# Two-layer cross-attention with LoRA-expert and low-rank-mixture feed-forward networks

A Trainium2 kernel in Tile, and a series of changes to it. Each change is traced through the code, then its result is given.

The kernel keeps sixteen 128-by-512 activation tiles `xt[b]` in SBUF and takes them through two layers, each a cross-attention and a feed-forward part, in four groups of four. TensorE writes PSUM tiles from three pools (`mm` four slots, `tr` two, `acc` two), VectorE and ScalarE evacuate them, GpSimd does some elementwise work, and DMAs load weights and move blocks for transposes. In the second layer a loop over steps `s` calls `score(s)`, then `values` and `project` for `b = s - AHEAD`, and `take` pops further units from the list `fill` when their due step has come. Tile derives the waits from the accesses to each tile and hands a tag's slots out in the order in which the code first writes them. The wrappers `matmul` and `transpose` additionally keep the TensorE instructions that the second layer issues through them in code order.

## The inputs

The reference program's inputs, by name, type and shape:

~~~text
x: float32 [16, 128, 512]
ctx_512: float32 [16, 128, 128]
g_xattn: float32 [2]
g_ffn: float32 [2]
L0_xattn_Wq: float32 [2048, 512]
L0_xattn_w_kc_q: float32 [16, 128, 384]
L0_xattn_w_kc_kv: float32 [16, 128, 128]
L0_xattn_W_qr: float32 [16, 384, 64]
L0_xattn_W_kr: float32 [16, 128, 64]
L0_xattn_Wo: float32 [512, 2048]
L0_ffn_Wr: float32 [512, 8]
L0_ffn_br: float32 [8]
L0_ffn_W1: float32 [512, 2048]
L0_ffn_b1: float32 [2048]
L0_ffn_W2: float32 [2048, 512]
L0_ffn_b2: float32 [512]
L0_ffn_A1: float32 [8, 16, 512]
L0_ffn_B1: float32 [8, 2048, 16]
L0_ffn_A2: float32 [8, 16, 2048]
L0_ffn_B2: float32 [8, 512, 16]
L1_xattn_Wq: float32 [512, 512]
L1_xattn_Wkv_expand: float32 [1024, 128]
L1_xattn_Wout: float32 [512, 512]
L1_ffn_U: float32 [8, 512, 64]
L1_ffn_V: float32 [8, 64, 512]
L1_ffn_W1: float32 [512, 512]
L1_ffn_b1: float32 [512]
L1_ffn_W2: float32 [512, 8]
L1_ffn_b2: float32 [8]
~~~

## The kernel

This version passes the check below.

~~~python
from contextlib import ExitStack
import concourse.bass as bass
import concourse.tile as tile
from concourse import mybir
from concourse.bass import ts
from concourse.masks import make_causal_mask, make_identity
from concourse._compat import with_exitstack
F32 = mybir.dt.float32
AF = mybir.ActivationFunctionType
ALU = mybir.AluOpType
AX = mybir.AxisListType
PSUM = bass.MemoryType.PSUM
P = 128
NB = 16
D = 512
ND = D // P
GB = 4
NG = NB // GB
GT = GB * P
H = 16
NPAIR = H // 2
R = 64
QC = 3
FF = 2048
NF = FF // P
E = 8
ER = 16
LORA_SCALE = 2.0
HD = 32
K2 = 8
BK = 32
NK = P // BK
AHEAD = 2
R2 = 64
EPS = 1e-5
MASKED = -3.4028234663852886e38
@with_exitstack
def kernel_body(
    ctx: ExitStack,
    tc: tile.TileContext,
    x, kvc, g_x, g_f,
    wq, wcqT, wqr, wckv, woT, wkr, sin_t, cos_t,
    f_wr, f_br, f_w1, f_b1, f_w2, f_b2, f_a1T, f_b1T, f_a2T, f_b2T,
    a_wqT, a_wkvT, a_woT,
    m_vT, m_uT, m_w1, m_b1, m_w2, m_b2,
    out,
):
    nc = tc.nc
    const = ctx.enter_context(tc.tile_pool(name="const", bufs=1))
    xp = ctx.enter_context(tc.tile_pool(name="xp", bufs=1))
    wp = ctx.enter_context(tc.tile_pool(name="wp", bufs=1))
    lnp = ctx.enter_context(tc.tile_pool(name="lnp", bufs=2))
    ps_mm = ctx.enter_context(tc.tile_pool(name="ps_mm", bufs=4, space=PSUM))
    ps_tr = ctx.enter_context(tc.tile_pool(name="ps_tr", bufs=2, space=PSUM))
    ps_acc = ctx.enter_context(tc.tile_pool(name="ps_acc", bufs=2, space=PSUM))
    def mm_tile(name):
        return ps_mm.tile([P, 512], F32, tag="mm", name=name)
    def tr_tile(name):
        return ps_tr.tile([P, 512], F32, tag="tr", name=name)
    def acc_tile(name):
        return ps_acc.tile([P, 512], F32, tag="acc", name=name)
    flip = [0]
    def evacuate(dst, src):
        flip[0] ^= 1
        if flip[0]:
            nc.vector.tensor_copy(dst, src)
        else:
            nc.scalar.copy(dst, src)
    ident = const.tile([P, P], F32, name="ident")
    make_identity(nc, ident)
    causal = const.tile([P, P], F32, name="causal")
    make_causal_mask(nc, causal, mask_val=MASKED)
    eps_t = const.tile([P, 1], F32, name="eps_t")
    nc.gpsimd.memset(eps_t, EPS)
    order = const.tile([P, E], F32, name="order")
    for e in range(E):
        nc.gpsimd.memset(order[:, e : e + 1], float(E - e))
    xt = []
    for b in range(NB):
        t = xp.tile([P, D], F32, tag=f"x{b}", name=f"x{b}")
        xt.append(t)
    gates = const.tile([P, 4], F32, name="gates")
    gate_x = [gates[:, i : i + 1] for i in range(2)]
    gate_f = [gates[:, 2 + i : 3 + i] for i in range(2)]
    wkr_sb = wp.tile([P, H * R], F32, tag="w4", name="wkr_sb")
    fq = wp.tile([P, ND, H * R], F32, tag="w16", name="fq")
    fo = wp.tile([P, H, D], F32, tag="w32a", name="fo")
    wr_sb = const.tile([P, ND, E], F32, name="wr_sb")
    br_sb = const.tile([P, E], F32, name="br_sb")
    bias1_sb = const.tile([P, NF], F32, name="bias1_sb")
    mw2_sb = const.tile([P, ND, BK], F32, name="mw2_sb")
    nc.gpsimd.memset(mw2_sb, 0.0)
    mb1_sb = const.tile([P, ND], F32, name="mb1_sb")
    mb2_sb = const.tile([P, K2], F32, name="mb2_sb")
    def layernorm_T(layer, g):
        n = f"{layer}_{g}"
        xnT = lnp.tile([P, ND, GT], F32, tag="xnT", name=f"xnT_{n}", bufs=1)
        mv = lnp.tile([P, GB, 2], F32, tag="mv", name=f"mv_{n}")
        for i in range(GB):
            st = lnp.tile([P, 6], F32, tag="st", name=f"st_{n}_{i}")
            nc.vector.bn_stats(st, xt[g * GB + i])
            nc.vector.bn_aggr(mv[:, i, :], st)
        rstd = lnp.tile([P, GB], F32, tag="rstd", name=f"rstd_{n}")
        nc.scalar.activation(rstd, mv[:, :, 1], AF.Sqrt, bias=eps_t)
        nc.vector.reciprocal(rstd, rstd)
        for i in range(GB):
            xn = lnp.tile([P, D], F32, tag="xn", name=f"xn_{n}_{i}")
            nc.vector.tensor_scalar(
                xn, xt[g * GB + i], mv[:, i, 0:1], rstd[:, i : i + 1],
                ALU.subtract, ALU.mult,
            )
            tr = tr_tile(f"xtr_{n}_{i}")
            for c in range(ND):
                nc.tensor.transpose(tr[:, ts(c, P)], xn[:, ts(c, P)], ident)
            evacuate(xnT[:, :, ts(i, P)], tr.rearrange("p (c t) -> p c t", t=P))
        return xnT
    def matmul(*args, **kw):
        tc.keep_in_program_order(nc.tensor.matmul(*args, **kw))
    def transpose(*args):
        tc.keep_in_program_order(nc.tensor.transpose(*args))
    def residual(b, ps, gate):
        nc.vector.scalar_tensor_tensor(xt[b], ps, gate, xt[b], ALU.mult, ALU.add)
    def exp_normalised(small, src, dst, n):
        nmx = small.tile([P, 4], F32, tag="nmx", name=f"nmx_{n}")
        nc.vector.tensor_reduce(
            nmx, src.rearrange("p (i l) -> p i l", l=P), AX.X, ALU.max, negate=True
        )
        den = small.tile([P, 4], F32, tag="den", name=f"den_{n}")
        for i in range(4):
            nc.scalar.activation(
                dst[:, ts(i, P)], src[:, ts(i, P)], AF.Exp,
                bias=nmx[:, i : i + 1], accum_out=den[:, i : i + 1],
            )
        rden = small.tile([P, 4], F32, tag="rden", name=f"rden_{n}")
        nc.vector.reciprocal(rden, den)
        d3 = dst.rearrange("p (i l) -> p i l", l=P)
        nc.gpsimd.tensor_tensor(
            d3, d3, rden.unsqueeze(2).to_broadcast([P, 4, P]), ALU.mult
        )
    with tc.tile_pool(name="a0", bufs=2) as ap, tc.tile_pool(name="a0s", bufs=3) as sp:
        cos_sb = ap.tile([P, P], F32, name="cos_sb", bufs=1)
        sin_sb = ap.tile([P, P], F32, name="sin_sb", bufs=1)
        def load_kv(g):
            kv = ap.tile([P, GB, P], F32, tag="kv", name=f"kv_{g}", bufs=1)
            nc.sync.dma_start(
                out=kv, in_=kvc[g * GB : (g + 1) * GB].rearrange("b l d -> l b d")
            )
            return kv
        def rope(g, kv):
            kvr = ap.tile([P, GB, P], F32, tag="kvr", name=f"kvr_{g}", bufs=1)
            rot = ap.tile([P, GB, P], F32, tag="e", name=f"rot_{g}", bufs=3)
            half = P // 2
            cos_b = cos_sb.unsqueeze(1).to_broadcast([P, GB, P])
            nc.gpsimd.tensor_tensor(kvr, kv, cos_b, ALU.mult)
            for lo, hi in ((0, half), (half, 0)):
                nc.gpsimd.tensor_tensor(
                    rot[:, :, lo : lo + half], kv[:, :, hi : hi + half],
                    sin_sb[:, lo : lo + half].unsqueeze(1).to_broadcast([P, GB, half]),
                    ALU.mult,
                )
            nc.gpsimd.tensor_tensor(
                kvr[:, :, :half], kvr[:, :, :half], rot[:, :, :half], ALU.subtract
            )
            nc.gpsimd.tensor_tensor(
                kvr[:, :, half:], kvr[:, :, half:], rot[:, :, half:], ALU.add
            )
            tr = tr_tile(f"kvtr_{g}")
            for i in range(GB):
                nc.tensor.transpose(tr[:, ts(i, P)], kvr[:, i, :], ident)
            kvT = ap.tile([P, GT], F32, tag="kv", name=f"kvT_{g}", bufs=1)
            evacuate(kvT, tr)
            return kvr, kvT
        def key(g, p, kvT):
            k_ps = mm_tile(f"k_ps{g}_{p}")
            nc.tensor.matmul(k_ps, wkr_sb[:, ts(p, P)], kvT, start=True, stop=True)
            k_p = ap.tile([P, GT], F32, tag=f"k{p}", name=f"k_{g}_{p}", bufs=1)
            evacuate(k_p, k_ps)
            return k_p
        def query(g, p, xnT):
            q_ps = mm_tile(f"q_ps{g}_{p}")
            for c in range(ND):
                nc.tensor.matmul(
                    q_ps, fq[:, c, ts(p, P)], xnT[:, c, :],
                    start=(c == 0), stop=(c == ND - 1),
                )
            q_p = ap.tile([P, GT], F32, tag=f"q{p}", name=f"q_{g}_{p}", bufs=1)
            evacuate(q_p, q_ps)
            return q_p
        kvr_0 = kvT_0 = xnT_0 = None
        k_0, q_0 = [], []
        with tc.tile_pool(name="fold", bufs=3, side="right") as fp:
            kv_0 = load_kv(0)
            for b in range(GB):
                nc.scalar.dma_start(out=xt[b], in_=x[b])
            loaded = []
            def load_pair(p):
                wq_p = fp.tile([P, 2, D], F32, tag="wq", name=f"wq_{p}")
                wcq_p = fp.tile([P, 2, QC, P], F32, tag="wcq", name=f"wcq_{p}")
                wqr_p = fp.tile([P, 2, QC, R], F32, tag="wqr", name=f"wqr_{p}")
                hs = slice(2 * p, 2 * p + 2)
                nc.sync.dma_start(
                    out=wcq_p, in_=wcqT[hs].rearrange("h (p c) k -> p h c k", c=QC)
                )
                nc.sync.dma_start(
                    out=wqr_p, in_=wqr[hs].rearrange("h (p c) r -> p h c r", c=QC)
                )
                nc.sync.dma_start(
                    out=wq_p,
                    in_=wq[2 * p * P : (2 * p + 2) * P, :].rearrange("(h p) d -> p h d", p=P),
                )
                loaded.append((wq_p, wcq_p, wqr_p))
            load_pair(0)
            nc.scalar.dma_start(out=cos_sb, in_=cos_t)
            nc.scalar.dma_start(out=sin_sb, in_=sin_t)
            nc.scalar.dma_start(out=wkr_sb, in_=wkr)
            nc.scalar.dma_start(out=gates[:, 0:2], in_=g_x.partition_broadcast(P))
            nc.scalar.dma_start(out=gates[:, 2:4], in_=g_f.partition_broadcast(P))
            nc.scalar.activation(gates, gates, AF.Tanh)
            def fold_first(p):
                _, wcq_p, wqr_p = loaded[p]
                m_sb = fp.tile([P, 2, R], F32, tag="m", name=f"m_{p}")
                for j in range(2):
                    m_ps = mm_tile(f"m_ps{p}_{j}")
                    for c in range(QC):
                        nc.tensor.matmul(
                            m_ps[:, : 2 * R], wcq_p[:, j, c, :], wqr_p[:, :, c, :],
                            start=(c == 0), stop=(c == QC - 1),
                        )
                    nc.vector.tensor_copy(m_sb[:, j, :], m_ps[:, ts(j, R)])
                return m_sb
            def fold_second(p, m_sb):
                wq_p = loaded[p][0]
                for j in range(2):
                    f_ps = mm_tile(f"f_ps{p}_{j}")
                    for c in range(ND):
                        nc.tensor.matmul(
                            f_ps[:, ts(c, P)], wq_p[:, j, ts(c, P)], m_sb,
                            start=True, stop=True,
                        )
                    nc.scalar.copy(
                        fq[:, :, ts(2 * p + j, R)],
                        f_ps.rearrange("p (c r) -> p c r", r=P)[:, :, ts(j, R)],
                    )
            for p in range(1, 3):
                load_pair(p)
            m_next = fold_first(0)
            kvr_0, kvT_0 = rope(0, kv_0)
            for p in range(NPAIR):
                m_now = m_next
                if p + 3 < NPAIR:
                    load_pair(p + 3)
                if p + 1 < NPAIR:
                    m_next = fold_first(p + 1)
                fold_second(p, m_now)
                k_0.append(key(0, p, kvT_0))
                if p == 0:
                    xnT_0 = layernorm_T("a0", 0)
                q_0.append(query(0, p, xnT_0))
            for p in range(NPAIR):
                wckv_p = fp.tile([P, 2, P], F32, tag="wckv", name=f"wckv_{p}", bufs=4)
                nc.sync.dma_start(
                    out=wckv_p, in_=wckv[2 * p : 2 * p + 2].rearrange("h k d -> k h d")
                )
                wo_p = fp.tile([P, 2, D], F32, tag="wo", name=f"wo_{p}", bufs=4)
                nc.sync.dma_start(
                    out=wo_p,
                    in_=woT[2 * p * P : (2 * p + 2) * P, :].rearrange("(h p) d -> p h d", p=P),
                )
                for j in range(2):
                    o_ps = mm_tile(f"o_ps{p}_{j}")
                    nc.tensor.matmul(
                        o_ps, wckv_p[:, j, :], wo_p[:, j, :], start=True, stop=True
                    )
                    evacuate(fo[:, 2 * p + j, :], o_ps)
        for b in range(GB, NB):
            nc.scalar.dma_start(out=xt[b], in_=x[b])
        wf_pool = tc.tile_pool(name="wf", bufs=1, side="right")
        wf = wf_pool.__enter__()
        w1_sb = wf.tile([P, ND, FF], F32, tag="w1_sb", name="w1_sb")
        nc.sync.dma_start(out=w1_sb, in_=f_w1.rearrange("(c p) f -> p c f", p=P))
        a1_sb = wf.tile([P, ND, E * ER], F32, name="a1_sb")
        nc.sync.dma_start(out=a1_sb, in_=f_a1T.rearrange("(c p) r -> p c r", p=P))
        b1_sb = wf.tile([P, FF], F32, name="b1_sb")
        nc.sync.dma_start(out=b1_sb, in_=f_b1T)
        a2_sb = wf.tile([P, NF, E * ER], F32, name="a2_sb")
        nc.sync.dma_start(out=a2_sb, in_=f_a2T.rearrange("(c p) r -> p c r", p=P))
        b2_sb = wf.tile([P, D], F32, name="b2_sb")
        nc.sync.dma_start(out=b2_sb, in_=f_b2T)
        nc.sync.dma_start(out=wr_sb, in_=f_wr.rearrange("(c p) e -> p c e", p=P))
        nc.sync.dma_start(out=br_sb, in_=f_br.partition_broadcast(P))
        nc.sync.dma_start(out=bias1_sb, in_=f_b1.rearrange("(c p) -> p c", p=P))
        bias2_sb = wf.tile([P, D], F32, name="bias2_sb")
        nc.sync.dma_start(out=bias2_sb, in_=f_b2.partition_broadcast(P))
        nc.sync.dma_start(out=mw2_sb[:, :, :K2], in_=m_w2.rearrange("(c p) e -> p c e", p=P))
        nc.sync.dma_start(out=mb1_sb, in_=m_b1.rearrange("(c p) -> p c", p=P))
        nc.sync.dma_start(out=mb2_sb, in_=m_b2.partition_broadcast(P))
        for g in range(NG):
            if g == 0:
                kvr, k_r, q_r = kvr_0, k_0, q_0
            else:
                kvr, kvT = rope(g, load_kv(g))
                xnT = layernorm_T("a0", g)
                k_r, q_r = [], []
                for p in range(NPAIR):
                    k_r.append(key(g, p, kvT))
                    q_r.append(query(g, p, xnT))
            def attend(i, hf):
                scores = [mm_tile(f"s_ps{g}_{i}_{hf}_{j}") for j in range(2)]
                for n in range(4):
                    p = 4 * hf + n
                    for j in range(2):
                        rows = slice(j * R, (j + 1) * R)
                        nc.tensor.matmul(
                            scores[j][:, ts(n, P)],
                            q_r[p][rows, ts(i, P)], k_r[p][rows, ts(i, P)],
                            start=True, stop=True,
                        )
                es = []
                for j in range(2):
                    n = f"{g}_{i}_{hf}_{j}"
                    e = ap.tile([P, 4 * P], F32, tag="e", name=f"e_{n}", bufs=3)
                    exp_normalised(sp, scores[j], e, f"a0_{n}")
                    es.append(e)
                return es
            def gather(i, hf, es):
                cx = []
                for j in range(2):
                    n = f"{g}_{i}_{hf}_{j}"
                    tr = tr_tile(f"etr_{n}")
                    for m in range(4):
                        nc.tensor.transpose(tr[:, ts(m, P)], es[j][:, ts(m, P)], ident)
                    eT = ap.tile([P, 4 * P], F32, tag="eT", name=f"eT_{n}")
                    evacuate(eT, tr)
                    c_ps = acc_tile(f"c_ps{n}")
                    nc.tensor.matmul(c_ps, kvr[:, i, :], eT, start=True, stop=True)
                    c_sb = ap.tile(
                        [P, 4 * P], F32, tag=f"c{hf}{j}", name=f"c_{n}", bufs=1
                    )
                    evacuate(c_sb, c_ps)
                    cx.append(c_sb)
                return cx
            steps = [(i, hf) for i in range(GB) for hf in range(2)]
            ahead, cx = attend(*steps[0]), {}
            for s, (i, hf) in enumerate(steps):
                now = ahead
                if s + 1 < len(steps):
                    ahead = attend(*steps[s + 1])
                cx[hf] = gather(i, hf, now)
                if hf == 0:
                    continue
                o_ps = mm_tile(f"y_ps{g}_{i}")
                for h in range(H):
                    nc.tensor.matmul(
                        o_ps, cx[h // 8][h % 2][:, ts(h % 8 // 2, P)], fo[:, h, :],
                        start=(h == 0), stop=(h == H - 1),
                    )
                residual(g * GB + i, o_ps, gate_x[0])
    w2_sb = wp.tile([P, NF, D], F32, tag="w32a", name="w2_sb")
    for s in range(2):
        rows = slice(s * FF // 2, (s + 1) * FF // 2)
        nc.sync.dma_start(
            out=w2_sb[:, s * NF // 2 : (s + 1) * NF // 2, :],
            in_=f_w2[rows].rearrange("(c p) d -> p c d", p=P),
        )
    aqo_sb = wp.tile([P, 2 * ND, D], F32, tag="w16", name="aqo_sb")
    nc.sync.dma_start(out=aqo_sb[:, :ND, :], in_=a_wqT.rearrange("(c p) d -> p c d", p=P))
    nc.sync.dma_start(out=aqo_sb[:, ND:, :], in_=a_woT.rearrange("(c p) d -> p c d", p=P))
    akv_sb = wp.tile([P, 2 * D], F32, tag="w4", name="akv_sb")
    nc.sync.dma_start(out=akv_sb, in_=a_wkvT)
    with tc.tile_pool(name="f0", bufs=1) as fp, tc.tile_pool(name="f0t", bufs=4) as tp, \
            tc.tile_pool(name="f0s", bufs=1) as sp:
        for g in range(NG):
            xnT = layernorm_T("f0", g)
            r_ps = mm_tile(f"r_ps{g}")
            for i in range(GB):
                for c in range(ND):
                    nc.tensor.matmul(
                        r_ps[:, ts(i, E)], xnT[:, c, ts(i, P)], wr_sb[:, c, :],
                        start=(c == 0), stop=(c == ND - 1),
                    )
            def small(name, w=E):
                shape = [P, GB, w] if w > 1 else [P, GB]
                return sp.tile(shape, F32, tag=name, name=f"{name}_{g}")
            def per_token(v):
                return v.unsqueeze(2).to_broadcast([P, GB, E])
            pr = small("pr")
            nc.vector.tensor_tensor(
                pr, r_ps[:, : GB * E].rearrange("p (i e) -> p i e", e=E),
                br_sb.unsqueeze(1).to_broadcast([P, GB, E]), ALU.add,
            )
            top = small("top", 1)
            nc.vector.tensor_reduce(top, pr, AX.X, ALU.max)
            nc.vector.tensor_tensor(pr, pr, per_token(top), ALU.subtract)
            nc.scalar.activation(pr, pr, AF.Exp)
            tot = small("tot", 1)
            nc.vector.tensor_reduce(tot, pr, AX.X, ALU.add)
            nc.vector.reciprocal(tot, tot)
            nc.vector.tensor_tensor(pr, pr, per_token(tot), ALU.mult)
            w_k, sel_k = [], []
            for k in range(2):
                w = small(f"w{k}", 1)
                nc.vector.tensor_reduce(w, pr, AX.X, ALU.max)
                sel = small(f"sel{k}")
                nc.vector.tensor_tensor(sel, pr, per_token(w), ALU.is_equal)
                nc.vector.tensor_tensor(
                    sel, sel, order.unsqueeze(1).to_broadcast([P, GB, E]), ALU.mult
                )
                first = small(f"first{k}", 1)
                nc.vector.tensor_reduce(first, sel, AX.X, ALU.max)
                nc.vector.tensor_tensor(sel, sel, per_token(first), ALU.is_equal)
                if k == 0:
                    nc.vector.scalar_tensor_tensor(pr, sel, -4.0, pr, ALU.mult, ALU.add)
                w_k.append(w)
                sel_k.append(sel)
            wsum = small("wsum", 1)
            nc.vector.tensor_tensor(wsum, w_k[0], w_k[1], ALU.add)
            selT, wT = [], []
            for k in range(2):
                for what, dst in (("sel", selT), ("w", wT)):
                    wide = tp.tile([P, GB * E, ER], F32, tag="t", name=f"{what}x_{g}_{k}")
                    if what == "sel":
                        src = sel_k[k].rearrange("p i e -> p (i e)")
                        nc.gpsimd.tensor_copy(
                            wide, src.unsqueeze(2).to_broadcast([P, GB * E, ER])
                        )
                    else:
                        nc.gpsimd.tensor_copy(
                            wide.rearrange("p (i e) r -> p i (e r)", e=E),
                            w_k[k].unsqueeze(2).to_broadcast([P, GB, P]),
                        )
                    wide = wide.rearrange("p (i e) r -> p i (e r)", e=E)
                    tr = tr_tile(f"{what}tr_{g}_{k}")
                    for i in range(GB):
                        nc.tensor.transpose(tr[:, ts(i, P)], wide[:, i, :], ident)
                    t = fp.tile([P, GT], F32, tag=f"{what}T{k}", name=f"{what}T_{g}_{k}")
                    evacuate(t, tr)
                    dst.append(t)
            t_ps = mm_tile(f"t_ps{g}")
            for c in range(ND):
                nc.tensor.matmul(
                    t_ps, a1_sb[:, c, :], xnT[:, c, :], start=(c == 0), stop=(c == ND - 1)
                )
            t1 = []
            for k in range(2):
                t = fp.tile([P, GT], F32, tag=f"t1_{k}", name=f"t1_{g}_{k}")
                nc.vector.scalar_tensor_tensor(
                    t, t_ps, LORA_SCALE, selT[k], ALU.mult, ALU.mult
                )
                t1.append(t)
            t2_ps = [acc_tile(f"t2_ps{g}_{k}") for k in range(2)]
            mix = []
            def up(f):
                h_ps = mm_tile(f"h_ps{g}_{f}")
                for c in range(ND):
                    nc.tensor.matmul(
                        h_ps, w1_sb[:, c, ts(f, P)], xnT[:, c, :],
                        start=(c == 0), stop=(c == ND - 1),
                    )
                base = tp.tile([P, GT], F32, tag="t", name=f"base_{g}_{f}")
                nc.scalar.activation(
                    base, h_ps, AF.Identity, bias=bias1_sb[:, f : f + 1]
                )
                act = []
                for k in range(2):
                    l_ps = mm_tile(f"l_ps{g}_{f}_{k}")
                    nc.tensor.matmul(
                        l_ps, b1_sb[:, ts(f, P)], t1[k], start=True, stop=True
                    )
                    a = tp.tile([P, GT], F32, tag="t", name=f"a_{g}_{f}_{k}")
                    nc.vector.tensor_tensor(a, l_ps, base, ALU.add)
                    nc.scalar.activation(a, a, AF.Gelu_apprx_tanh)
                    nc.vector.tensor_tensor(a, a, wT[k], ALU.mult)
                    act.append(a)
                m = fp.tile([P, GT], F32, tag=f"mix{f}", name=f"mix_{g}_{f}")
                nc.gpsimd.tensor_tensor(m, act[0], act[1], ALU.add)
                mix.append(m)
                return act
            def adapt(f, act):
                for k in range(2):
                    nc.tensor.matmul(
                        t2_ps[k], a2_sb[:, f, :], act[k],
                        start=(f == 0), stop=(f == NF - 1),
                    )
            for f in range(NF):
                adapt(f, up(f))
            t2 = []
            for k in range(2):
                t = tp.tile([P, GT], F32, tag="t", name=f"t2_{g}_{k}")
                nc.vector.scalar_tensor_tensor(
                    t, t2_ps[k], LORA_SCALE, selT[k], ALU.mult, ALU.mult
                )
                t2.append(t)
            nc.gpsimd.tensor_tensor(t2[0], t2[0], t2[1], ALU.add)
            for i in range(GB):
                y_ps = mm_tile(f"fy_ps{g}_{i}")
                for f in range(NF):
                    nc.tensor.matmul(
                        y_ps, mix[f][:, ts(i, P)], w2_sb[:, f, :],
                        start=(f == 0), stop=False,
                    )
                nc.tensor.matmul(
                    y_ps, t2[0][:, ts(i, P)], b2_sb, start=False, stop=True
                )
                y = tp.tile([P, D], F32, tag="t", name=f"fy_{g}_{i}")
                nc.vector.scalar_tensor_tensor(
                    y, bias2_sb, wsum[:, i : i + 1], y_ps, ALU.mult, ALU.add
                )
                residual(g * GB + i, y, gate_f[0])
    wf_pool.__exit__(None, None, None)
    wm = ctx.enter_context(tc.tile_pool(name="wm", bufs=1, side="right"))
    mw_sb = wm.tile([P, 3 * ND, D], F32, name="mw_sb")
    for i, w in enumerate((m_w1, m_vT, m_uT)):
        nc.sync.dma_start(
            out=mw_sb[:, i * ND : (i + 1) * ND, :], in_=w.rearrange("(c p) d -> p c d", p=P)
        )
    scratch = wp.tile([P, 4, H, P], F32, tag="w32a", name="scratch")
    nc.gpsimd.memset(scratch[:, : AHEAD + 1], 0.0)
    with tc.tile_pool(name="l1", bufs=2) as ap, tc.tile_pool(name="l1s", bufs=3) as sp, \
            tc.tile_pool(name="l1d", bufs=2, space=bass.MemoryType.DRAM) as dp:
        scale = 1.0 / float(HD) ** 0.5
        causal_b = causal.unsqueeze(1).to_broadcast([P, 4, P])
        other = ap.tile([P, H, P], F32, tag="eb", name="other_blocks", bufs=1)
        tokens = {}
        def moments(layer, g):
            mv = tokens.get((layer, g))
            if mv is None:
                mv = sp.tile([P, GB, 2], F32, tag=f"mv_{layer}", name=f"mv_{layer}_{g}")
                tokens[layer, g] = mv
                if layer == "a1":
                    for i in range(GB):
                        moment(layer, g, i)
            return mv
        def moment(layer, g, i):
            st = lnp.tile([P, 6], F32, tag="st", name=f"st_{layer}_{g}_{i}")
            nc.vector.bn_stats(st, xt[g * GB + i])
            nc.vector.bn_aggr(moments(layer, g)[:, i, :], st)
        def deviations(layer, g, mv):
            rstd = sp.tile([P, GB], F32, tag=f"rstd_{layer}", name=f"rstd_{layer}_{g}")
            nc.scalar.activation(rstd, mv[:, :, 1], AF.Sqrt, bias=eps_t)
            nc.vector.reciprocal(rstd, rstd)
            return rstd
        def normal(layer, g, i, mv, rstd):
            xn = lnp.tile([P, D], F32, tag="xn", name=f"xn_{layer}_{g}_{i}")
            nc.vector.tensor_scalar(
                xn, xt[g * GB + i], mv[:, i, 0:1], rstd[:, i : i + 1],
                ALU.subtract, ALU.mult,
            )
            return xn
        def layernorm_T_by_blocks(layer, g):
            n = f"{layer}_{g}"
            xb = ap.tile([P, ND, GB, P], F32, tag="xb", name=f"xb_{n}", bufs=1)
            pool = ap if layer == "a1" else lnp
            xnT = pool.tile([P, ND, GT], F32, tag="xnT", name=f"xnT_{n}", bufs=1)
            mv = moments(layer, g)
            rstd = deviations(layer, g, mv)
            for i in range(GB):
                xn = normal(layer, g, i, mv, rstd)
                nc.vector.transpose(xb[:, :, i, :], xn.rearrange("p (c w) -> p c w", c=ND))
            src = xb.rearrange("p c b (j t) -> p (c b) j t", t=BK)
            dst = xnT.rearrange("p c (b t) -> p (c b) t", t=P)
            for i in range(NK):
                for j in range(NK):
                    nc.sync.dma_start(
                        out=dst[ts(j, BK), :, ts(i, BK)], in_=src[ts(i, BK), :, j, :]
                    )
            return xnT
        kv, kvT, xa, ks, qs = {}, {}, {}, {}, {}
        def prepare(g):
            kv[g] = ap.tile([P, GB, P], F32, tag="kv", name=f"kv1_{g}", bufs=1)
            nc.sync.dma_start(
                out=kv[g], in_=kvc[g * GB : (g + 1) * GB].rearrange("b l d -> l b d")
            )
            xa[g] = layernorm_T_by_blocks("a1", g) if g else layernorm_T("a1", g)
            ks[g], qs[g] = [], []
        def latents(g):
            tr = tr_tile(f"kv1tr_{g}")
            for i in range(GB):
                transpose(tr[:, ts(i, P)], kv[g][:, i, :], ident)
            kvT[g] = ap.tile([P, GT], F32, tag="kvT", name=f"kv1T_{g}", bufs=1)
            evacuate(kvT[g], tr)
        def keys(g, c):
            k_ps = tr_tile(f"k1_ps{g}_{c}")
            matmul(k_ps, akv_sb[:, ts(c, P)], kvT[g], start=True, stop=True)
            k_c = ap.tile([P, GT], F32, tag=f"k{c}", name=f"k1_{g}_{c}", bufs=1)
            evacuate(k_c, k_ps)
            ks[g].append(k_c)
        def queries(g, c):
            q_ps = tr_tile(f"q1_ps{g}_{c}")
            for d in range(ND):
                matmul(
                    q_ps, aqo_sb[:, d, ts(c, P)], xa[g][:, d, :],
                    start=(d == 0), stop=(d == ND - 1),
                )
            q_c = ap.tile([P, GT], F32, tag=f"q{c}", name=f"q1_{g}_{c}")
            evacuate(q_c, q_ps)
            qs[g].append(q_c)
        vs, eTs, oTs = {}, {}, {}
        def score(b):
            g, i = divmod(b, GB)
            v_ps = tr_tile(f"v1_ps{b}")
            matmul(
                v_ps, kvT[g][:, ts(i, P)], akv_sb[:, D:], start=True, stop=True
            )
            vs[b] = ap.tile([P, D], F32, tag="v", name=f"v1_{b}", bufs=AHEAD + 1)
            nc.scalar.copy(vs[b], v_ps)
            scores = [mm_tile(f"s1_ps{b}_{j}") for j in range(4)]
            for jp in range(2):
                for c in range(ND):
                    for j in (2 * jp, 2 * jp + 1):
                        rows = slice(j * HD, (j + 1) * HD)
                        matmul(
                            scores[j][:, ts(c, P)],
                            qs[g][c][rows, ts(i, P)], ks[g][c][rows, ts(i, P)],
                            start=True, stop=True,
                        )
            eb = scratch[:, AHEAD + 1] if b % 2 else other
            eT = eTs[b] = scratch[:, b % (AHEAD + 1)]
            for j in range(4):
                e = ap.tile([P, 4 * P], F32, tag="e", name=f"e1_{b}_{j}", bufs=4)
                nc.vector.scalar_tensor_tensor(
                    e.rearrange("p (c l) -> p c l", l=P),
                    scores[j].rearrange("p (c l) -> p c l", l=P),
                    scale, causal_b, ALU.mult, ALU.add,
                )
                exp_normalised(sp, e, e, f"a1_{b}_{j}")
                nc.vector.transpose(
                    eb[:, 4 * j : 4 * j + 4, :], e.rearrange("p (c l) -> p c l", l=P)
                )
            for q in range(NK):
                for k in range(q + 1):
                    nc.sync.dma_start(
                        out=eT[ts(k, BK), :, ts(q, BK)], in_=eb[ts(q, BK), :, ts(k, BK)]
                    )
        def values(b):
            o_ps = acc_tile(f"o1_ps{b}")
            for c in range(ND):
                for j in range(4):
                    h = 4 * c + j
                    matmul(
                        o_ps[j * HD : (j + 1) * HD, ts(c, P)],
                        vs[b][:, ts(h, HD)], eTs[b][:, 4 * j + c, :],
                        start=True, stop=True,
                    )
            oTs[b] = ap.tile([P, 4 * P], F32, tag="oT", name=f"o1T_{b}", bufs=1)
            nc.scalar.copy(oTs[b], o_ps)
        def project(b):
            y_ps = acc_tile(f"y1_ps{b}")
            for c in range(ND):
                matmul(
                    y_ps, oTs[b][:, ts(c, P)], aqo_sb[:, ND + c, :],
                    start=(c == 0), stop=(c == ND - 1),
                )
            residual(b, y_ps, gate_x[1])
            moment("f1", b // GB, b % GB)
        xf, hs, share, avT = {}, {}, {}, {}
        ready = {"projected": 0, "ranked": GB}
        def advance(what, n):
            ready[what] += n
            g = len(xf)
            if g < NG and ready["projected"] >= GB * (g + 1) and ready["ranked"] >= GB * (g + 1):
                hs[g], avT[g] = [], []
                if g < NG - 1:
                    xf[g] = layernorm_T_by_blocks("f1", g)
                else:
                    mv = moments("f1", g)
                    last.extend((mv, deviations("f1", g, mv)))
                    xf[g] = lnp.tile([P, ND, GT], F32, tag="xnT", name=f"xnT_f1_{g}", bufs=1)
        last = []
        def normalise_last(i):
            g = NG - 1
            xn = normal("f1", g, i, *last)
            tr = tr_tile(f"xtr_f1_{g}_{i}")
            for c in range(ND):
                transpose(tr[:, ts(c, P)], xn[:, ts(c, P)], ident)
            evacuate(xf[g][:, :, ts(i, P)], tr.rearrange("p (c t) -> p c t", t=P))
        def hidden(g, c):
            h_ps = tr_tile(f"h1_ps{g}_{c}")
            for d in range(ND):
                matmul(
                    h_ps, mw_sb[:, d, ts(c, P)], xf[g][:, d, :],
                    start=(d == 0), stop=(d == ND - 1),
                )
            h_c = ap.tile([P, GT], F32, tag=f"h{c}", name=f"h1_{g}_{c}", bufs=1)
            nc.scalar.activation(h_c, h_ps, AF.Relu, bias=mb1_sb[:, c : c + 1])
            hs[g].append(h_c)
        def shares(g):
            l_ps = tr_tile(f"l1_ps{g}")
            for i in range(GB):
                for c in range(ND):
                    matmul(
                        l_ps[ts(i, BK), :P], mw2_sb[:, c, :], hs[g][c][:, ts(i, P)],
                        start=(c == 0), stop=(c == ND - 1),
                    )
            lt = sp.tile([P, NK, BK], F32, tag="lt", name=f"lt_{g}", bufs=1)
            nc.vector.transpose(lt.rearrange("p n k -> p (n k)"), l_ps[:, :P])
            al = lt[:, :, :K2]
            nc.vector.tensor_tensor(
                al, al, mb2_sb.unsqueeze(1).to_broadcast([P, NK, K2]), ALU.add
            )
            red = sp.tile([P, NK], F32, tag="red", name=f"red_{g}")
            red_b = red.unsqueeze(2).to_broadcast([P, NK, K2])
            nc.vector.tensor_reduce(red, al, AX.X, ALU.max)
            nc.vector.tensor_tensor(al, al, red_b, ALU.subtract)
            nc.scalar.activation(al, al, AF.Exp)
            nc.vector.tensor_reduce(red, al, AX.X, ALU.add)
            nc.vector.reciprocal(red, red)
            nc.vector.tensor_tensor(al, al, red_b, ALU.mult)
            ls = sp.tile([P, P], F32, tag="ls", name=f"ls_{g}", bufs=1)
            nc.vector.transpose(ls, lt.rearrange("p n k -> p (n k)"))
            held = dp.tile([K2, GT], F32, tag="held", name=f"held_{g}")
            for i in range(GB):
                nc.sync.dma_start(out=held[:, ts(i, P)], in_=ls[i * BK : i * BK + K2, :])
            share[g] = ap.tile([P, ND, GT], F32, tag="share", name=f"share_{g}", bufs=1)
            pairs = held.rearrange("(c j) t -> j c t", j=2)
            for j in range(2):
                nc.sync.dma_start(
                    out=share[g][ts(j, R2)], in_=pairs[j].partition_broadcast(R2)
                )
        def ranks(g, c):
            v_ps = tr_tile(f"vx_ps{g}_{c}")
            for d in range(ND):
                matmul(
                    v_ps, mw_sb[:, ND + d, ts(c, P)], xf[g][:, d, :],
                    start=(d == 0), stop=(d == ND - 1),
                )
            a = share[g][:, c, :]
            nc.vector.tensor_tensor(a, v_ps, a, ALU.mult)
            avT[g].append(a)
            advance("ranked", 1)
        def mixture(g, i):
            y_ps = acc_tile(f"my_ps{g}_{i}")
            for c in range(ND):
                matmul(
                    y_ps, avT[g][c][:, ts(i, P)], mw_sb[:, 2 * ND + c, :],
                    start=(c == 0), stop=(c == ND - 1),
                )
            b = g * GB + i
            residual(b, y_ps, gate_f[1])
            nc.sync.dma_start(out=out[b], in_=xt[b])
            if g == NG - 2:
                normalise_last(i)
        def prepare_units(g):
            yield 0, lambda: prepare(g)
            for c in range(ND):
                yield 4, lambda c=c: queries(g, c)
        def ffn_units(g):
            for c in range(ND):
                yield 4, lambda c=c: hidden(g, c)
            yield 1, lambda: shares(g)
            for c in range(ND):
                yield 4, lambda c=c: ranks(g, c)
            for i in range(GB):
                yield 4, lambda i=i: mixture(g, i)
        fill = []
        for g in range(1, NG):
            fill += [(GB * g - GB - 1 if g > 1 else 0, n, u) for n, u in prepare_units(g)]
            if g >= 2:
                f = g - 2
                fill += [(GB * f + GB + AHEAD, n, u) for n, u in ffn_units(f)]
        units = list(ffn_units(NG - 2))
        fill += [(NB + AHEAD - 4, n, u) for n, u in units[:-GB]]
        fill += [(NB + AHEAD, n, u) for n, u in units[-GB:]]
        def take(step, matmuls):
            while fill and matmuls > 0 and fill[0][0] <= step:
                _, n, unit = fill.pop(0)
                unit()
                matmuls -= n
        for _, unit in prepare_units(0):
            unit()
        latents(0)
        for c in range(ND):
            keys(0, c)
        for s in range(NB + AHEAD):
            b = s - AHEAD
            if s < NB:
                score(s)
            turn = s < NB - 1 and s % GB == GB - 1
            if turn:
                latents(s // GB + 1)
            take(s, 4)
            if b >= 0:
                values(b)
            if turn:
                for c in range(ND):
                    keys(s // GB + 1, c)
            take(s, 4)
            if b >= 0:
                project(b)
                advance("projected", 1)
            take(s, 5)
        take(NB + AHEAD, 1000)
        for _, unit in ffn_units(NG - 1):
            unit()
def _rope_tables():
    import numpy as np
    inv = np.float32(1.0) / np.power(
        np.float32(10000.0), np.arange(0, P, 2, dtype=np.float32) / np.float32(P)
    )
    freqs = np.arange(P, dtype=np.float32)[:, None] * inv.astype(np.float32)[None, :]
    sin = np.repeat(np.sin(freqs), 2, axis=-1).astype(np.float32)
    cos = np.repeat(np.cos(freqs), 2, axis=-1).astype(np.float32)
    return sin, cos
def kernel(**inputs):
    import numpy as np
    import concourse.bacc as bacc
    from concourse.bass_utils import run_bass_kernel_spmd as run
    a = {k: np.asarray(v) for k, v in inputs.items()}
    sin, cos = _rope_tables()
    arrays = {
        "x": a["x"],
        "kvc": a["ctx_512"],
        "g_x": a["g_xattn"],
        "g_f": a["g_ffn"],
        "wq": a["L0_xattn_Wq"],
        "wcqT": a["L0_xattn_w_kc_q"].transpose(0, 2, 1),
        "wqr": a["L0_xattn_W_qr"],
        "wckv": a["L0_xattn_w_kc_kv"],
        "woT": a["L0_xattn_Wo"].T,
        "wkr": a["L0_xattn_W_kr"].transpose(1, 0, 2).reshape(P, H * R),
        "sin_t": sin,
        "cos_t": cos,
        "f_wr": a["L0_ffn_Wr"],
        "f_br": a["L0_ffn_br"],
        "f_w1": a["L0_ffn_W1"],
        "f_b1": a["L0_ffn_b1"],
        "f_w2": a["L0_ffn_W2"],
        "f_b2": a["L0_ffn_b2"],
        "f_a1T": a["L0_ffn_A1"].reshape(E * ER, D).T,
        "f_b1T": a["L0_ffn_B1"].transpose(0, 2, 1).reshape(E * ER, FF),
        "f_a2T": a["L0_ffn_A2"].reshape(E * ER, FF).T,
        "f_b2T": a["L0_ffn_B2"].transpose(0, 2, 1).reshape(E * ER, D),
        "a_wqT": a["L1_xattn_Wq"].T,
        "a_wkvT": a["L1_xattn_Wkv_expand"].T,
        "a_woT": a["L1_xattn_Wout"].T,
        "m_vT": a["L1_ffn_V"].reshape(K2 * R2, D).T,
        "m_uT": a["L1_ffn_U"].transpose(0, 2, 1).reshape(K2 * R2, D),
        "m_w1": a["L1_ffn_W1"],
        "m_b1": a["L1_ffn_b1"],
        "m_w2": a["L1_ffn_W2"],
        "m_b2": a["L1_ffn_b2"],
    }
    nc = bacc.Bacc("TRN2", target_bir_lowering=False, num_devices=1)
    sent, aps = {}, []
    for name, v in arrays.items():
        v = np.ascontiguousarray(v)
        sent[f"in_{name}"] = v
        aps.append(
            nc.dram_tensor(
                f"in_{name}", v.shape, mybir.dt.from_np(v.dtype), kind="ExternalInput"
            ).ap()
        )
    aps.append(nc.dram_tensor("out_0", (NB, P, D), F32, kind="ExternalOutput").ap())
    with tile.TileContext(nc) as tc:
        kernel_body(tc, *aps)
    r = run(nc, [sent], core_ids=[0])
    return r.results[0]["out_0"]
~~~

## The check

Each version is built for the chip and then run in the instruction-level simulator with its race detector on. The run must end, and the outputs must be finite and agree with the reference within bounds. A version can fail by a data race (a PSUM bank conflict among them), a semaphore race, a deadlock, NaN or inf, wrong values, a read of memory that it has not written, or a refusal by the build. The simulator fills memory that was never written with NaN and refuses most reads of bytes that still belong to an earlier tile. Tile gives a tile its slot at its first write; tiles of one tag take their slots in the order in which the code first writes them, while other ready work may be reordered; a deadlock over slots is found when the kernel is built.

## Change 1, to the kernel above

~~~diff
--- before.py
+++ after.py
@@ -38,7 +38,7 @@
 def kernel_body(
     ctx: ExitStack,
     tc: tile.TileContext,
-    x, kvc, g_x, g_f,
+    x, kvc, kvcT, g_x, g_f,
     wq, wcqT, wqr, wckv, woT, wkr, sin_t, cos_t,
     f_wr, f_br, f_w1, f_b1, f_w2, f_b2, f_a1T, f_b1T, f_a2T, f_b2T,
     a_wqT, a_wkvT, a_woT,
@@ -564,11 +564,12 @@
                         out=dst[ts(j, BK), :, ts(i, BK)], in_=src[ts(i, BK), :, j, :]
                     )
             return xnT
-        kv, kvT, xa, ks, qs = {}, {}, {}, {}, {}
+        kvT, xa, ks, qs = {}, {}, {}, {}
         def prepare(g):
-            kv[g] = ap.tile([P, GB, P], F32, tag="kv", name=f"kv1_{g}", bufs=1)
+            kvT[g] = ap.tile([P, GT], F32, tag="kvT", name=f"kv1T_{g}")
             nc.sync.dma_start(
-                out=kv[g], in_=kvc[g * GB : (g + 1) * GB].rearrange("b l d -> l b d")
+                out=kvT[g].rearrange("d (b l) -> d b l", l=P),
+                in_=kvcT[:, g * GB : (g + 1) * GB, :],
             )
             xa[g] = layernorm_T_by_blocks("a1", g) if g else layernorm_T("a1", g)
             ks[g], qs[g] = [], []
@@ -753,7 +754,7 @@
                 yield 4, lambda i=i: mixture(g, i)
         fill = []
         for g in range(1, NG):
-            fill += [(GB * g - GB - 1 if g > 1 else 0, n, u) for n, u in prepare_units(g)]
+            fill += [(GB * g - GB - 1, n, u) for n, u in prepare_units(g)]
             if g >= 2:
                 f = g - 2
                 fill += [(GB * f + GB + AHEAD, n, u) for n, u in ffn_units(f)]
@@ -767,22 +768,18 @@
                 matmuls -= n
         for _, unit in prepare_units(0):
             unit()
-        latents(0)
         for c in range(ND):
             keys(0, c)
         for s in range(NB + AHEAD):
             b = s - AHEAD
             if s < NB:
                 score(s)
-            turn = s < NB - 1 and s % GB == GB - 1
-            if turn:
-                latents(s // GB + 1)
+            if s < NB - 1 and s % GB == GB - 1:
+                for c in range(ND):
+                    keys(s // GB + 1, c)
             take(s, 4)
             if b >= 0:
                 values(b)
-            if turn:
-                for c in range(ND):
-                    keys(s // GB + 1, c)
             take(s, 4)
             if b >= 0:
                 project(b)
@@ -809,6 +806,7 @@
     arrays = {
         "x": a["x"],
         "kvc": a["ctx_512"],
+        "kvcT": a["ctx_512"].transpose(2, 0, 1),
         "g_x": a["g_xattn"],
         "g_f": a["g_ffn"],
         "wq": a["L0_xattn_Wq"],
~~~

The change loads a host-transposed context straight into a two-slot kvT in prepare, drops the latents calls, moves keys ahead of values, and makes group 1's prepare_units due at step -1. Two things are to be checked: whether each kvT slot is rewritten only after the last keys and score reads of its earlier group, and whether keys(g + 1) rewrites k{c} only after group g's last score.

`kvT[g]` is created without `bufs=`, so it uses the two slots of pool `l1`, and group 2 is the first to reuse one. `prepare_units(2)` is due at step 3. Step 3 calls `score(3)`, the last reader of `kvT[0]`, before its first `take(s, 4)`. `prepare_units(3)` is due at 7 but stands in `fill` behind the thirteen units of `ffn_units(0)`, which start at step 6, so it is taken in step 9, after `score(7)`. For group 1, due steps -1 and 0 both mean the first `take` of step 0. Each reuse therefore waits only for matmuls kept earlier. The loads fall in steps 0, 3 and 9, ahead of `keys` in steps 3, 7 and 11, and `kvcT` is ordered d, b, l, the column order that `ts(i, P)` reads.

`k{c}` has one slot. In step 3 the calls to `keys(1, c)` stand after `score(3)`, whose matmuls are the last reads of group 0's keys and precede them in the kept order. The evacuations thus wait for nothing later, the two `tr` slots keep turning over, and `score(4)` is the first reader. `values(1)`, now behind `keys`, feeds none of this.

Verdict: it passes the check.

Result: the version passed the check.

## Change 2, on top of change 1

~~~diff
--- before.py
+++ after.py
@@ -571,14 +571,8 @@
                 out=kvT[g].rearrange("d (b l) -> d b l", l=P),
                 in_=kvcT[:, g * GB : (g + 1) * GB, :],
             )
-            xa[g] = layernorm_T_by_blocks("a1", g) if g else layernorm_T("a1", g)
+            xa[g] = layernorm_T_by_blocks("a1", g)
             ks[g], qs[g] = [], []
-        def latents(g):
-            tr = tr_tile(f"kv1tr_{g}")
-            for i in range(GB):
-                transpose(tr[:, ts(i, P)], kv[g][:, i, :], ident)
-            kvT[g] = ap.tile([P, GT], F32, tag="kvT", name=f"kv1T_{g}", bufs=1)
-            evacuate(kvT[g], tr)
         def keys(g, c):
             k_ps = tr_tile(f"k1_ps{g}_{c}")
             matmul(k_ps, akv_sb[:, ts(c, P)], kvT[g], start=True, stop=True)
@@ -754,7 +748,7 @@
                 yield 4, lambda i=i: mixture(g, i)
         fill = []
         for g in range(1, NG):
-            fill += [(GB * g - GB - 1, n, u) for n, u in prepare_units(g)]
+            fill += [(-1, n, u) for n, u in prepare_units(g)]
             if g >= 2:
                 f = g - 2
                 fill += [(GB * f + GB + AHEAD, n, u) for n, u in ffn_units(f)]
~~~

The change normalises group 0 with layernorm_T_by_blocks, deletes the uncalled latents, and gives every prepare_units entry in fill a due step of -1. Two things are to be checked: whether xa[0] reaches its queries in the same layout through xb and xnT, and whether each kvT and q{c} slot taken by a later group's prepare_units has its last score read earlier in the kept matmul order.

`nc.vector.transpose` turns each 32 by 32 block of `xn` within itself, into `xb`, and sixteen DMAs carry block `(i, j)` of `xb` to `dst[ts(j, BK), :, ts(i, BK)]`. Row 32j+u, column 32i+v of every 128-column block then holds feature 32j+u of token 32i+v, which is what `queries(0, c)` reads. The one `xnT` slot of `ap` passes on after `queries(0, 3)`. The layout holds.

The takes of 4, 4 and 5 in step 0 consume group 1. With due step -1, step 1 goes on with group 2, after `score(1)` but before `score(2)`. Both slots of `q0` and of `q1` hold groups 0 and 1, and group 0's are read up to `score(3)`. `queries(2, 0)` and `queries(2, 1)` fill the two `tr` slots, and their copies wait for `q0` and `q1`. `queries(2, 2)` needs a third `tr` slot.

Its matmul is kept ahead of those of `score(2)` and `score(3)`, so the reads that would free `q0` and `q1` are never issued, and the circle is closed. The load of `kvT[2]` waits on it too: `kvT[0]` is last read by the `v_ps` matmul of `score(3)`. The build deadlocks.

Verdict: it deadlocks.

Result: the version deadlocked.

~~~text
DeadlockException: Deadlock detected!
Tile kv1T_2_5896 (needed by I-5897, InstDMACopy from kernel.py::570) is waiting for a slot of tag 'kvT' of pool 'l1' (bufs=2); all of that tag's slots are held by kv1T_0_5556, kv1T_1_5734.
Tile q1_2_0_5949 (needed by I-5950, InstTensorCopy from kernel.py::66) is waiting for a slot of tag 'q0' of pool 'l1' (bufs=2); all of that tag's slots are held by q1_0_0_5609, q1_1_0_5787.
Tile q1_ps2_2_5958 (needed by I-5959, InstMatmult from kernel.py::118) is waiting for a slot of tag 'tr' of pool 'ps_tr' (bufs=2); all of that tag's slots are held by q1_ps2_0_5944, q1_ps2_1_5951.
Tile q1_2_1_5956 (needed by I-5957, InstTensorCopy from kernel.py::68) is waiting for a slot of tag 'q1' of pool 'l1' (bufs=2); all of that tag's slots are held by q1_0_1_5616, q1_1_1_5794.
[cut]
~~~

## Change 3, on top of change 1

This one passes the check and is taken as given; some later changes start from it.

~~~diff
--- before.py
+++ after.py
@@ -573,12 +573,6 @@
             )
             xa[g] = layernorm_T_by_blocks("a1", g) if g else layernorm_T("a1", g)
             ks[g], qs[g] = [], []
-        def latents(g):
-            tr = tr_tile(f"kv1tr_{g}")
-            for i in range(GB):
-                transpose(tr[:, ts(i, P)], kv[g][:, i, :], ident)
-            kvT[g] = ap.tile([P, GT], F32, tag="kvT", name=f"kv1T_{g}", bufs=1)
-            evacuate(kvT[g], tr)
         def keys(g, c):
             k_ps = tr_tile(f"k1_ps{g}_{c}")
             matmul(k_ps, akv_sb[:, ts(c, P)], kvT[g], start=True, stop=True)
~~~

## Change 4, on top of change 3

~~~diff
--- before.py
+++ after.py
@@ -114,10 +114,6 @@
                 nc.tensor.transpose(tr[:, ts(c, P)], xn[:, ts(c, P)], ident)
             evacuate(xnT[:, :, ts(i, P)], tr.rearrange("p (c t) -> p c t", t=P))
         return xnT
-    def matmul(*args, **kw):
-        tc.keep_in_program_order(nc.tensor.matmul(*args, **kw))
-    def transpose(*args):
-        tc.keep_in_program_order(nc.tensor.transpose(*args))
     def residual(b, ps, gate):
         nc.vector.scalar_tensor_tensor(xt[b], ps, gate, xt[b], ALU.mult, ALU.add)
     def exp_normalised(small, src, dst, n):
@@ -575,14 +571,14 @@
             ks[g], qs[g] = [], []
         def keys(g, c):
             k_ps = tr_tile(f"k1_ps{g}_{c}")
-            matmul(k_ps, akv_sb[:, ts(c, P)], kvT[g], start=True, stop=True)
+            nc.tensor.matmul(k_ps, akv_sb[:, ts(c, P)], kvT[g], start=True, stop=True)
             k_c = ap.tile([P, GT], F32, tag=f"k{c}", name=f"k1_{g}_{c}", bufs=1)
             evacuate(k_c, k_ps)
             ks[g].append(k_c)
         def queries(g, c):
             q_ps = tr_tile(f"q1_ps{g}_{c}")
             for d in range(ND):
-                matmul(
+                nc.tensor.matmul(
                     q_ps, aqo_sb[:, d, ts(c, P)], xa[g][:, d, :],
                     start=(d == 0), stop=(d == ND - 1),
                 )
@@ -593,7 +589,7 @@
         def score(b):
             g, i = divmod(b, GB)
             v_ps = tr_tile(f"v1_ps{b}")
-            matmul(
+            nc.tensor.matmul(
                 v_ps, kvT[g][:, ts(i, P)], akv_sb[:, D:], start=True, stop=True
             )
             vs[b] = ap.tile([P, D], F32, tag="v", name=f"v1_{b}", bufs=AHEAD + 1)
@@ -603,7 +599,7 @@
                 for c in range(ND):
                     for j in (2 * jp, 2 * jp + 1):
                         rows = slice(j * HD, (j + 1) * HD)
-                        matmul(
+                        nc.tensor.matmul(
                             scores[j][:, ts(c, P)],
                             qs[g][c][rows, ts(i, P)], ks[g][c][rows, ts(i, P)],
                             start=True, stop=True,
@@ -631,7 +627,7 @@
             for c in range(ND):
                 for j in range(4):
                     h = 4 * c + j
-                    matmul(
+                    nc.tensor.matmul(
                         o_ps[j * HD : (j + 1) * HD, ts(c, P)],
                         vs[b][:, ts(h, HD)], eTs[b][:, 4 * j + c, :],
                         start=True, stop=True,
@@ -641,7 +637,7 @@
         def project(b):
             y_ps = acc_tile(f"y1_ps{b}")
             for c in range(ND):
-                matmul(
+                nc.tensor.matmul(
                     y_ps, oTs[b][:, ts(c, P)], aqo_sb[:, ND + c, :],
                     start=(c == 0), stop=(c == ND - 1),
                 )
@@ -666,12 +662,12 @@
             xn = normal("f1", g, i, *last)
             tr = tr_tile(f"xtr_f1_{g}_{i}")
             for c in range(ND):
-                transpose(tr[:, ts(c, P)], xn[:, ts(c, P)], ident)
+                nc.tensor.transpose(tr[:, ts(c, P)], xn[:, ts(c, P)], ident)
             evacuate(xf[g][:, :, ts(i, P)], tr.rearrange("p (c t) -> p c t", t=P))
         def hidden(g, c):
             h_ps = tr_tile(f"h1_ps{g}_{c}")
             for d in range(ND):
-                matmul(
+                nc.tensor.matmul(
                     h_ps, mw_sb[:, d, ts(c, P)], xf[g][:, d, :],
                     start=(d == 0), stop=(d == ND - 1),
                 )
@@ -682,7 +678,7 @@
             l_ps = tr_tile(f"l1_ps{g}")
             for i in range(GB):
                 for c in range(ND):
-                    matmul(
+                    nc.tensor.matmul(
                         l_ps[ts(i, BK), :P], mw2_sb[:, c, :], hs[g][c][:, ts(i, P)],
                         start=(c == 0), stop=(c == ND - 1),
                     )
@@ -714,7 +710,7 @@
         def ranks(g, c):
             v_ps = tr_tile(f"vx_ps{g}_{c}")
             for d in range(ND):
-                matmul(
+                nc.tensor.matmul(
                     v_ps, mw_sb[:, ND + d, ts(c, P)], xf[g][:, d, :],
                     start=(d == 0), stop=(d == ND - 1),
                 )
@@ -725,7 +721,7 @@
         def mixture(g, i):
             y_ps = acc_tile(f"my_ps{g}_{i}")
             for c in range(ND):
-                matmul(
+                nc.tensor.matmul(
                     y_ps, avT[g][c][:, ts(i, P)], mw_sb[:, 2 * ND + c, :],
                     start=(c == 0), stop=(c == ND - 1),
                 )
@@ -748,7 +744,7 @@
                 yield 4, lambda i=i: mixture(g, i)
         fill = []
         for g in range(1, NG):
-            fill += [(GB * g - GB - 1, n, u) for n, u in prepare_units(g)]
+            fill += [(-1, n, u) for n, u in prepare_units(g)]
             if g >= 2:
                 f = g - 2
                 fill += [(GB * f + GB + AHEAD, n, u) for n, u in ffn_units(f)]
@@ -760,28 +756,29 @@
                 _, n, unit = fill.pop(0)
                 unit()
                 matmuls -= n
-        for _, unit in prepare_units(0):
-            unit()
-        for c in range(ND):
-            keys(0, c)
-        for s in range(NB + AHEAD):
-            b = s - AHEAD
-            if s < NB:
-                score(s)
-            if s < NB - 1 and s % GB == GB - 1:
-                for c in range(ND):
-                    keys(s // GB + 1, c)
-            take(s, 4)
-            if b >= 0:
-                values(b)
-            take(s, 4)
-            if b >= 0:
-                project(b)
-                advance("projected", 1)
-            take(s, 5)
-        take(NB + AHEAD, 1000)
-        for _, unit in ffn_units(NG - 1):
-            unit()
+        with tc.manual_schedule(engines={mybir.EngineType.PE}):
+            for _, unit in prepare_units(0):
+                unit()
+            for c in range(ND):
+                keys(0, c)
+            for s in range(NB + AHEAD):
+                b = s - AHEAD
+                if s < NB:
+                    score(s)
+                if s < NB - 1 and s % GB == GB - 1:
+                    for c in range(ND):
+                        keys(s // GB + 1, c)
+                take(s, 4)
+                if b >= 0:
+                    values(b)
+                take(s, 4)
+                if b >= 0:
+                    project(b)
+                    advance("projected", 1)
+                take(s, 5)
+            take(NB + AHEAD, 1000)
+            for _, unit in ffn_units(NG - 1):
+                unit()
 def _rope_tables():
     import numpy as np
     inv = np.float32(1.0) / np.power(
~~~

The change replaces the matmul and transpose wrappers with direct calls, wraps the second layer's main loop in tc.manual_schedule for TensorE, and makes every prepare_units entry due at step -1. Two things are to be checked: whether each q{c} and kvT slot is released by score reads placed before its next writer in the fixed TensorE order, and whether no call to the removed wrappers remains.

Every tag `q{c}` and the tag `kvT` has the two default slots of pool `l1`, taken by groups 0 and 1. The takes of step 0 use up group 1's units. With due step -1, step 1 takes `prepare(2)` and `queries(2, c)`, placed after `score(1)` and before `score(2)`. Group 0's `q{c}` tiles and `kvT[0]` are read up to `score(3)`, in step 3. So the load of `kvT[2]` waits for a slot, and so do the evacuations of `queries(2, 0)` and `queries(2, 1)` into `q0` and `q1`, while their products hold both `tr` slots.

The next TensorE instruction in the fixed order is the first matmul of `queries(2, 2)`, which needs a third `tr` slot. `tc.manual_schedule(engines={mybir.EngineType.PE})` lets nothing pass it, and the matmuls of `score(2)` and `score(3)`, the only ones that can free `q0`, `q1` and `kvT`, stand behind it. Each side waits for the other.

The wrappers themselves leave no gap: all ten functions that used them, from `keys` to `mixture`, now call `nc.tensor.matmul` or `nc.tensor.transpose` directly. The deadlock over slots ends the build.

Verdict: it deadlocks.

Result: the version deadlocked.

~~~text
DeadlockException: Deadlock detected!
Tile kv1T_2_5901 (needed by I-5902, InstDMACopy from kernel.py::566) is waiting for a slot of tag 'kvT' of pool 'l1' (bufs=2); all of that tag's slots are held by kv1T_0_5558, kv1T_1_5739.
Tile q1_2_0_5954 (needed by I-5955, InstTensorCopy from kernel.py::66) is waiting for a slot of tag 'q0' of pool 'l1' (bufs=2); all of that tag's slots are held by q1_0_0_5614, q1_1_0_5792.
Tile q1_ps2_2_5963 (needed by I-5964, InstMatmult from kernel.py::581) is waiting for a slot of tag 'tr' of pool 'ps_tr' (bufs=2); all of that tag's slots are held by q1_ps2_0_5949, q1_ps2_1_5956.
Tile q1_2_1_5961 (needed by I-5962, InstTensorCopy from kernel.py::68) is waiting for a slot of tag 'q1' of pool 'l1' (bufs=2); all of that tag's slots are held by q1_0_1_5621, q1_1_1_5799.
[cut]
~~~

## Change 5, on top of change 3

~~~diff
--- before.py
+++ after.py
@@ -571,7 +571,7 @@
                 out=kvT[g].rearrange("d (b l) -> d b l", l=P),
                 in_=kvcT[:, g * GB : (g + 1) * GB, :],
             )
-            xa[g] = layernorm_T_by_blocks("a1", g) if g else layernorm_T("a1", g)
+            xa[g] = layernorm_T_by_blocks("a1", g)
             ks[g], qs[g] = [], []
         def keys(g, c):
             k_ps = tr_tile(f"k1_ps{g}_{c}")
~~~

The change makes prepare use layernorm_T_by_blocks for group 0 as well, in place of layernorm_T. Two things are to be checked: whether the block transposes and DMAs through xb give xa[0] the layout that queries(0, c) reads, and whether the single xnT slot of ap passes from group 0 to group 1 only after all reads by queries(0, c).

`normal` gives `xn` with tokens on partitions, and `nc.vector.transpose` writes it to `xb[:, :, i, :]`. The Trainium skill, page "VectorE: DVE Perf Modes", states that this transpose works on 32 by 32 blocks only, so the blocks themselves must still move. Sixteen DMAs do that: block `(i, j)` goes to `dst[ts(j, BK), :, ts(i, BK)]`, which puts feature 32j+u of token 32i+v at row 32j+u, column 32i+v of each chunk and batch. All sixteen pairs of `i` and `j` occur, so `xa[0]` is fully written, with features on partitions and tokens along the row, as `xa[g][:, d, :]` is used.

The tag `xnT` of `ap` has `bufs=1`. `prepare_units(0)` runs `prepare(0)` and all four `queries(0, c)` before the loop, while `prepare(1)` comes from the first `take` of step 0. The DMAs into group 1's `xnT` therefore wait for matmuls that are kept earlier. Those four `queries` evacuate into fresh `q{c}` slots, so their `tr` tiles are freed without any later instruction. `xb` likewise has one slot, free once group 0's sixteen DMAs have read it.

Verdict: it passes the check.

Result: the version passed the check.

## Change 6, to the kernel above

~~~diff
--- before.py
+++ after.py
@@ -598,7 +598,7 @@
         def score(b):
             g, i = divmod(b, GB)
             v_ps = tr_tile(f"v1_ps{b}")
-            matmul(
+            nc.tensor.matmul(
                 v_ps, kvT[g][:, ts(i, P)], akv_sb[:, D:], start=True, stop=True
             )
             vs[b] = ap.tile([P, D], F32, tag="v", name=f"v1_{b}", bufs=AHEAD + 1)
@@ -608,7 +608,7 @@
                 for c in range(ND):
                     for j in (2 * jp, 2 * jp + 1):
                         rows = slice(j * HD, (j + 1) * HD)
-                        matmul(
+                        nc.tensor.matmul(
                             scores[j][:, ts(c, P)],
                             qs[g][c][rows, ts(i, P)], ks[g][c][rows, ts(i, P)],
                             start=True, stop=True,
@@ -730,7 +730,7 @@
         def mixture(g, i):
             y_ps = acc_tile(f"my_ps{g}_{i}")
             for c in range(ND):
-                matmul(
+                nc.tensor.matmul(
                     y_ps, avT[g][c][:, ts(i, P)], mw_sb[:, 2 * ND + c, :],
                     start=(c == 0), stop=(c == ND - 1),
                 )
@@ -753,7 +753,7 @@
                 yield 4, lambda i=i: mixture(g, i)
         fill = []
         for g in range(1, NG):
-            fill += [(GB * g - GB - 1 if g > 1 else 0, n, u) for n, u in prepare_units(g)]
+            fill += [(-1, n, u) for n, u in prepare_units(g)]
             if g >= 2:
                 f = g - 2
                 fill += [(GB * f + GB + AHEAD, n, u) for n, u in ffn_units(f)]
~~~

The change issues the matmuls of score and mixture without keep_in_program_order and makes every prepare_units entry in fill due at step -1. Two things are to be checked: whether score's tr and mm tiles can still take slots in code order beside the kept matmuls, and whether every q{c} slot that queries takes is released by score reads that need no later kept matmul.

`score(b)` writes one `tr` tile, `v_ps`, and four `mm` tiles. Only `score` uses `mm` in this layer. An `mm` tile is freed by the `nc.vector.scalar_tensor_tensor` into `e`, and an `e` tile by its block transpose, with no TensorE work between. That transpose waits for the DMAs of `score(b - 2)` to have read `eb`, and their target was last read, from `b` = 5 on, by `values(b - 5)`, in an earlier step. Step 1 now takes `queries(2, c)`, so `v_ps` of `score(2)` follows those four tiles in `tr`. The matmuls into `scores` need no `tr` slot and, no longer kept, can go first.

`queries(2, 0)` and `queries(2, 1)` fill `tr` and wait for `q0` and `q1`, and `queries(2, 2)` holds up the kept matmuls of `queries(2, 3)`. The matmuls into `scores` of `score(2)` and `score(3)` need only group 0's queries and keys and `mm` slots. They run and free group 0's `q{c}`, so the four queries evacuate and `v_ps` gets its turn. `vs[3]` needs `values(0)`, the next kept work, and `latents(1)` later frees `kv`.

Group 3 stands in `fill` behind `ffn_units(0)` and is taken in step 9, after `score(7)`. `mixture` reads results of earlier `ranks` and takes `acc` in code order.

Verdict: it passes the check.

Result: the version passed the check.

## Change 7, to the kernel above

~~~diff
--- before.py
+++ after.py
@@ -671,12 +671,12 @@
             xn = normal("f1", g, i, *last)
             tr = tr_tile(f"xtr_f1_{g}_{i}")
             for c in range(ND):
-                transpose(tr[:, ts(c, P)], xn[:, ts(c, P)], ident)
+                nc.tensor.transpose(tr[:, ts(c, P)], xn[:, ts(c, P)], ident)
             evacuate(xf[g][:, :, ts(i, P)], tr.rearrange("p (c t) -> p c t", t=P))
         def hidden(g, c):
             h_ps = tr_tile(f"h1_ps{g}_{c}")
             for d in range(ND):
-                matmul(
+                nc.tensor.matmul(
                     h_ps, mw_sb[:, d, ts(c, P)], xf[g][:, d, :],
                     start=(d == 0), stop=(d == ND - 1),
                 )
~~~

The change issues the transposes of normalise_last and the matmuls of hidden without keep_in_program_order. Two things are to be checked: whether their tr tiles, taken in code order with those of the kept matmuls, can always be filled and evacuated without waiting on a later kept matmul, and whether hidden reads xf[g] and rewrites h{c} only after normalisation and the earlier shares have finished.

A tile of `hidden(g, c)` is computed from `mw_sb` and `xf[g]` and evacuated by the `AF.Relu` activation into `h{c}`, whose one slot was last read by `shares(g - 1)`, earlier in the code. `normalise_last(i)` runs inside `mixture(2, i)`, after step 17. It reads `xt[12 + i]` and evacuates into `xf[3]`, whose `xnT` slot was last read by `ranks(2, 3)`. Neither chain contains a later kept matmul, so each `tr` tile is filled and freed in its turn. Interleaving does not disturb the sums: the Trainium skill's page "PSUM — Partial Sum Buffer" says a group's first matmul clears status bits in its own 2 KiB bank only, and a `tr` tile is one whole bank.

`advance` creates `xf[g]` after `project` of the group's last tile, in steps 5, 9 and 13, and `hidden` of groups 0 to 2 starts in steps 6, 10 and 14. Group 3's `hidden` follows all four evacuations into `xf[3]`. Tile makes each matmul wait for the writes of the `xf[g]` it reads, and each write of `h{c}` for the reads by the preceding `shares`. Both orders come from tile accesses, which the dropped wrapper did not supply.

Verdict: it passes the check.

Result: the version passed the check.
